# A change to a kernel

A Trainium2 kernel in Tile for eight cores. Each change is traced through the code before it is run; then its result is given, and at the end why.

## The inputs

From the reference program:

~~~python
kernel_name = 'mk_decoder_postln_d1_seqx_r8_92580d'
~~~

The reference program's inputs, by name, type and shape, before any split over the cores:

~~~text
x: bfloat16 [32, 56, 128]
ctx_1024: bfloat16 [32, 1500, 128]
L0_attn_w_qkv: bfloat16 [128, 384]
L0_attn_proj_matrix: bfloat16 [16, 8, 32]
L0_attn_w_out: bfloat16 [128, 128]
L0_attn_b_out: bfloat16 [128]
L0_xattn_Wq: bfloat16 [128, 128]
L0_xattn_bq: bfloat16 [128]
L0_xattn_Wk: bfloat16 [128, 128]
L0_xattn_bk: bfloat16 [128]
L0_xattn_Wv: bfloat16 [128, 128]
L0_xattn_bv: bfloat16 [128]
L0_xattn_Wo: bfloat16 [128, 128]
L0_xattn_bo: bfloat16 [128]
L0_ffn_W1: bfloat16 [128, 512]
L0_ffn_b1: bfloat16 [512]
L0_ffn_quantum_phases: bfloat16 [512]
L0_ffn_quantum_weights_real: bfloat16 [512]
L0_ffn_quantum_weights_imag: bfloat16 [512]
L0_ffn_W2: bfloat16 [512, 128]
L0_ffn_b2: bfloat16 [128]
~~~

## The kernel

This version passes the check below. Parts that the changes do not touch are left out, as marked.

~~~python
import contextlib
import numpy as np
import ml_dtypes
import concourse.bass as bass
from concourse import mybir
BF = mybir.dt.bfloat16
F32 = mybir.dt.float32
ACT = mybir.ActivationFunctionType
ALU = mybir.AluOpType
ENG = mybir.EngineType
NQ = 56
NB = 4
KC = 125
NC = 12
TP = 2
EPS = 1e-5
MAGIC = 12582912.0
TWO_PI = float(2.0 * np.pi)
SCALE = float(1.0 / np.sqrt(8.0))
def input_shard_spec():
    core = ("core_a", "core_b", "hbm")
    return {"x": (core, None, None), "ctx_1024": (core, None, None)}
def _constants():
# ... lines 24 to 26 left out
    pmask = (p // 8 == np.arange(16)[None]).astype(np.float32)
    hmask = (p % 64 // 8 == np.arange(8)[None]).astype(np.float32)
    eps = np.float32(1e-8)
    parts = []
# ... lines 31 to 35 left out
    zep[0:3] = np.array(parts)[:, None]
    return np.concatenate([ident, kvmask, pmask, zep, hmask], 1).astype(ml_dtypes.bfloat16)
def _selections():
    m = np.arange(64)
    sel = np.zeros((128, 4, 64))
    for s in range(2):
        mine = m[m // 8 % 2 == s]
        sel[32 * (mine // 16) + mine % 16, s, mine] = 1
        sel[32 * (mine // 16) + 16 + mine % 16, 2 + s, mine] = 1
    return sel.reshape(128, 256).astype(ml_dtypes.bfloat16)
def kernel(tc, ins, outs):
# ... lines 47 to 51 left out
    with contextlib.ExitStack() as es:
        one = es.enter_context(tc.tile_pool(name="one", bufs=1))
        wk = es.enter_context(tc.tile_pool(name="wk", bufs=3))
        pp = es.enter_context(tc.tile_pool(name="pp", bufs=5))
        ps_o = es.enter_context(tc.tile_pool(name="ps_o", bufs=1, space=bass.MemoryType.PSUM))
        ps_m = es.enter_context(tc.tile_pool(name="ps_m", bufs=3, space=bass.MemoryType.PSUM))
        head = es.enter_context(contextlib.ExitStack())
        ps_h = head.enter_context(tc.tile_pool(name="ps_h", bufs=4, space=bass.MemoryType.PSUM))
        es.enter_context(tc.manual_schedule(engines={ENG.PE, ENG.Activation, ENG.DVE, ENG.Pool, ENG.SP}))
        tiles = []
        def mtile(shape, dtype, tag, name):
            tiles.append(name)
            return ps_m.tile(shape, dtype, tag=tag, name=name)
        def mm(o, l, r, start=True, stop=True, **kw):
            return nc.tensor.matmul(o, l, r, start=start, stop=stop, skip_group_check=True, **kw)
        def mmc(o, l, r, start=True, stop=True):
            m = l.shape[-1]
            for j in range(0, m, 32):
                e = min(j + 32, m)
                mm(o[j:e], l[:, j:e], r, start, stop)
        def vcopy(o, i):
            return nc.vector.tensor_copy(out=o, in_=i)
        def acopy(o, i):
            return nc.scalar.copy(out=o, in_=i)
        def flat(t):
            return t.rearrange("p a b -> p (a b)")
        xt = one.tile([128, 2, 128], BF, name="xt")
        nc.vector.memset(xt[:], 0.0)
        xv = x.rearrange("(a b) n d -> b n a d", b=2)
        csa = one.tile([128, 216], BF, name="csa")
        ident, kvmask, pmask = csa[:, 0:128], csa[:, 128:160], csa[:, 160:176]
        zep, hmask = csa[:, 176:208], csa[:, 208:216]
        wqkv = one.tile([128, 384], BF, name="wqkv")
        proj = one.tile([128, 32], BF, name="proj")
        wraw = one.tile([128, 4, 128], BF, name="wraw")
        wout = one.tile([128, 128], BF, name="wout")
        w1 = one.tile([128, 512], BF, name="w1")
        w2 = one.tile([128, 4, 128], BF, name="w2")
        rows = one.tile([32, 128], BF, name="rows")
        brow = one.tile([128, 3, 128], BF, name="brow")
        b1row = one.tile([128, 512], BF, name="b1row")
        nc.vector.memset(rows[:], 0.0)
        nc.vector.memset(brow[:], 0.0)
        KEY = [0, 0, 0, 4]
        cT = [one.tile([128, 1504], BF, name=f"cT{b}") for b in range(NB)]
        kT = [one.tile([128, 1500], BF, name=f"kT{b}") for b in range(NB)]
        wT = one.tile([128, 4, 128], BF, name="wT")
        wvT, wqT, woT, wkT = (wT[:, i, :] for i in range(4))
        vv = [one.tile([128, NC, 8, 32], BF, name=f"vv{b}") for b in range(NB)]
        va = [one.tile([128, 4, 64], BF, name=f"va{b}") for b in range(NB)]
        def rows_of(b):
            return slice(64 * (b % 2), 64 * (b % 2) + NQ)
        crows = ctx.rearrange("b k d -> (b k) d")
        def load_ctx(b, lo, hi):
            r = 1500 * b - KEY[b]
            nc.sync.dma_start_transpose(out=cT[b][:, lo:hi], in_=crows[r + lo:r + hi])
        def load_w(e, i, n):
            e.dma_start(out=wraw[:, i, :], in_=ins["L0_xattn_" + n][:, :])
        nc.scalar.preload_act_table_set("natural_log_exp_and_others")
        nc.sync.dma_start(out=csa[:], in_=ca[:, :])
        nc.sync.dma_start(out=xt[0:NQ], in_=xv[0])
        nc.gpsimd.dma_start(out=xt[64:64 + NQ], in_=xv[1])
        nc.gpsimd.dma_start(out=proj[:], in_=ins["L0_attn_proj_matrix"].rearrange("h d f -> (h d) f"))
        nc.sync.dma_start(out=wqkv[:], in_=ins["L0_attn_w_qkv"][:, :])
        load_w(nc.gpsimd, 3, "Wk")
        load_w(nc.gpsimd, 0, "Wv")
        load_w(nc.gpsimd, 1, "Wq")
        nc.gpsimd.dma_start(out=brow[0:1, 0, :], in_=ins["L0_attn_b_out"][None, :])
        nc.gpsimd.dma_start(out=rows[0:1, :], in_=ins["L0_xattn_bq"][None, :])
        load_ctx(0, 0, 752)
        load_ctx(0, 752, 1504)
        nc.sync.dma_start(out=wout[:], in_=ins["L0_attn_w_out"][:, :])
        nc.sync.dma_start(out=rows[1:2, :], in_=ins["L0_xattn_bv"][None, :])
        for i, n in enumerate(("quantum_phases", "quantum_weights_real", "quantum_weights_imag")):
            nc.sync.dma_start(out=rows[4 + 4 * i:8 + 4 * i, :], in_=ins["L0_ffn_" + n].rearrange("(c p) -> c p", p=128))
        load_ctx(1, 0, 1504)
        load_w(nc.sync, 2, "Wo")
        load_ctx(2, 0, 1504)
        load_ctx(3, 0, 1504)
        nc.sync.dma_start(out=brow[0:1, 1, :], in_=ins["L0_xattn_bo"][None, :])
        nc.sync.dma_start(out=brow[0:1, 2, :], in_=ins["L0_ffn_b2"][None, :])
        for b in range(4):
            nc.gpsimd.memset(vv[b][:, :, :, 16:32], 1.0)
        for b in (2, 3):
            nc.gpsimd.memset(va[b][:], 0.0)
            nc.gpsimd.memset(va[b][rows_of(b), :, 32:64], 1.0)
        nc.gpsimd.memset(b1row[:], 0.0)
        mhalf = one.tile([128, 1], F32, name="mhalf")
        nc.vector.memset(mhalf[:], -0.5)
        magic = one.tile([128, 1], F32, name="magic")
        nc.vector.memset(magic[:], MAGIC)
        epsc = one.tile([128, 1], F32, name="epsc")
        nc.vector.memset(epsc[:], EPS)
        ones = one.tile([128, 128], BF, name="ones")
        nc.vector.memset(ones[:], 1.0)
        for b in range(2):
            nc.vector.memset(va[b][:], 0.0)
            nc.vector.memset(va[b][rows_of(b), :, 32:64], 1.0)
        x1b = one.tile([128, 2, 128], BF, name="x1b")
        x2b = one.tile([128, 2, 128], BF, name="x2b")
        x2T = one.tile([128, 2, 128], BF, name="x2T")
        frac = one.tile([128, 2, 4, 128], F32, name="frac")
        ob = one.tile([128, 2, 128], BF, name="ob")
        mine = one.tile([128, 128], BF, name="mine")
        mine2 = one.tile([NQ, 128], BF, name="mine2")
        last = one.tile([NQ, 128], BF, name="last")
        got, got1, got2 = (one.tile([NQ // TP, 8, TP * 128], BF, name=f"got{b}") for b in range(3))
        hello = one.tile([NQ // TP, 8, TP * 2], BF, name="hello")
        gotl = one.tile([NQ // TP, 8, TP * 128], BF, name="gotl")
        nc.vector.memset(x1b[:], 0.0)
        pbd = one.tile([128, 16, 32], BF, name="pbd")
        vecs = one.tile([128, 32], F32, name="vecs")
        hmf, bqm = (one.tile([128, 8], F32, name=n) for n in ("hmf", "bqm"))
        qbd = [one.tile([128, 8, NQ], BF, name=f"qbd{b}") for b in range(NB)]
        ste = [one.tile([128, 9], F32, name=f"ste{i}") for i in range(4)]
        def rstd_eps(mv, sl):
            rs = wk.tile([128, 1], F32, tag="rs", name="rse")
            nc.gpsimd.tensor_tensor(out=rs[sl], in0=mv[sl, 1:2], in1=mhalf[sl], op=ALU.pow)
            return rs
        def rstd_of(mv, sl, on_act, name):
            rs = wk.tile([128, 1], F32, tag="rs", name="rs" + name)
            if on_act:
                nc.scalar.activation(out=rs[sl], in_=mv[sl, 1:2], func=ACT.Ln, bias=epsc[sl])
                nc.scalar.activation(out=rs[sl], in_=rs[sl], func=ACT.Exp, scale=-0.5)
            else:
                nc.gpsimd.tensor_scalar(out=rs[sl], in0=mv[sl, 1:2], scalar1=EPS, scalar2=None, op0=ALU.add)
                nc.gpsimd.tensor_tensor(out=rs[sl], in0=rs[sl], in1=mhalf[sl], op=ALU.pow)
            return rs
        def stats(r, sl, name):
            st = wk.tile([128, 6], F32, tag="st", name="st" + name)
            mv = wk.tile([128, 2], F32, tag="mv", name="mv" + name)
            nc.vector.bn_stats(out=st[sl], in_=r)
            nc.vector.bn_aggr(out=mv[sl], in_=st[sl])
            return mv
        def normed(o, py, sl, mv, rs):
            return nc.vector.tensor_scalar(out=o, in0=py, scalar1=mv[sl, 0:1], scalar2=rs[sl], op0=ALU.subtract, op1=ALU.mult)
        def transpose(o, i, col):
            k, m = i.shape[0], i.shape[-1]
            idn = ident[0:k, 0:k] if k == 128 or i.base_partition() == 0 else ident[64:64 + k, 64:64 + k]
            if not col:
                return nc.tensor.transpose(o, i, idn)
            for j in range(0, m, 32):
                e = min(j + 32, m)
                nc.tensor.transpose(o[j:e], i[:, j:e], idn)
        qf = [one.tile([128, 4, 128], BF, name=f"qf{a}") for a in range(2)]
        kfs = [None, None]
        def features(a, first):
            t_ = (lambda o, i: nc.tensor.transpose(o, i, ident)) if first else (lambda o, i: transpose(o, i, True))
            m_ = mm if first else mmc
            tile, tag = (ps_h.tile, "h") if first else (mtile, "m")
            px = tile([128, 128], BF, tag=tag, name="px")
            t_(px[:], xt[:, a, :])
            xT = wk.tile([128, 128], BF, tag="xT", name="xT")
            vcopy(xT[:], px[:])
            yield 70, 150, 0
            pq = tile([128, 2, 128], F32, tag=tag, name="pq")
            m_(pq[:, 0, :], wqkv[:, 128:256], xT[:])
            m_(pq[:, 1, :], wqkv[:, 0:128], xT[:])
            pv = tile([128, 128], F32, tag=tag, name="pv")
            m_(pv[:], xT[:], wqkv[:, 256:384])
            kqT = wk.tile([128, 2, 128], BF, tag="kqT", name="kqT")
            cp = acopy if first else vcopy
            cp(kqT[:], pq[:])
            for b in (2 * a, 2 * a + 1):
                s = rows_of(b)
                cp(va[b][s, :, 0:32], pv[s].rearrange("p (c j) -> p c j", c=4))
            yield 200, 750, 0
            ke = wk.tile([128, 512], BF, tag="ke", name="ke")
            kr = wk.tile([128, 512], BF, tag="kr", name="kr")
            qe = wk.tile([128, 4, 128], BF, tag="qe", name="qe")
            if first:
                pk = [ps_h.tile([128, 256], F32, tag="h", name="pk") for i in range(2)]
                for i in range(2):
                    mm(pk[i][:], kqT[:, 0, :], flat(pbd[:, 8 * i:8 * i + 8, :]))
            else:
                pk = tile([128, 512], F32, tag=tag, name="pk")
                m_(pk[:], kqT[:, 0, :], flat(pbd[:]))
                nc.scalar.activation(out=ke[:], in_=pk[:], func=ACT.Exp)
                yield 260, 0, 1500
                nc.vector.tensor_scalar(out=ke[:], in0=ke[:], scalar1=1.0, scalar2=None, op0=ALU.min)
                nc.vector.scalar_tensor_tensor(out=kr[:], in0=pk[:], scalar=1.0, in1=ke[:], op0=ALU.add, op1=ALU.max)
            pf = tile([128, 4, 128], F32, tag=tag, name="pf")
            for c in range(4):
                m_(pf[:, c, :], flat(pbd[:, 4 * c:4 * c + 4, :]), kqT[:, 1, :])
            if first:
                for i in range(2):
                    ci = slice(256 * i, 256 * i + 256)
                    nc.scalar.activation(out=ke[:, ci], in_=pk[i][:], func=ACT.Exp)
                    nc.vector.tensor_scalar(out=kr[:, ci], in0=pk[i][:], scalar1=0.0, scalar2=None, op0=ALU.max)
                nc.vector.tensor_scalar(out=ke[:], in0=ke[:], scalar1=1.0, scalar2=None, op0=ALU.min)
            ws = (slice(0, 64), slice(64, 128)) if first else (slice(0, 128),)
            for w in ws:
                nc.scalar.activation(out=qe[:, :, w], in_=pf[:, :, w], func=ACT.Exp)
            kfs[a] = (ke, kr) if first else (kr,)
            yield 270, 950, 600
            for w in ws:
                nc.vector.tensor_scalar(out=qe[:, :, w], in0=qe[:, :, w], scalar1=1.0, scalar2=None, op0=ALU.min)
                nc.vector.scalar_tensor_tensor(out=qf[a][:, :, w], in0=pf[:, :, w], scalar=1.0, in1=qe[:, :, w],
                                               op0=ALU.add, op1=ALU.max)
                yield 0, 950, 0
        def attend(b, first):
            a, h, sl = b // 2, 64 * (b % 2), rows_of(b)
            w = sl
            tile, tag = (ps_h.tile, "h") if first else (mtile, "m")
            m_ = mm if first else mmc
            pkv = tile([128, 8, 32], F32, tag=tag, name="pkv")
            for c in range(4):
                for i, f in enumerate(kfs[a]):
                    m_(flat(pkv[:, 2 * c:2 * c + 2, :]), f[:, 128 * c:128 * c + 128], va[b][:, c, :],
                       i == 0 and (not first or c == 0), i == len(kfs[a]) - 1)
            km = wk.tile([128, 8, 32], BF, tag="kvm", name="kvm")
            nc.vector.tensor_tensor(out=km[:], in0=pkv[:], in1=kvmask.unsqueeze(1).broadcast_to([128, 8, 32]),
                                    op=ALU.mult)
            yield 140, 340, 0
            pa = tile([128, 2, NQ], F32, tag=tag, name="pa")
            for c in range(4):
                mm(pa[32 * c:32 * c + 32, 1, :], zep, ones[:, 0:NQ], True, False)
            for t in (1, 0):
                for c in range(4):
                    mm(pa[32 * c:32 * c + 32, t, :], km[:, 2 * c + t, :], qf[a][:, c, w], False, True)
            zr = wk.tile([128, NQ], F32, tag="zr", name="zr")
            nc.vector.reciprocal(out=zr[:], in_=pa[:, 1, :])
            aT = wk.tile([128, NQ], BF, tag="aT", name="aT")
            nc.vector.tensor_tensor(out=aT[:], in0=pa[:, 0, :], in1=zr[:], op=ALU.mult)
            if first:
                py = tile([128, 128], F32, tag=tag, name="py")
                m_(py[sl], ones[:, 0:NQ], brow[:, 0, :], True, False)
                m_(py[sl], ident[:, sl], xt[:, a, :], False, False)
            yield 110, 680, 0
            if not first:
                py = tile([128, 128], F32, tag=tag, name="py")
                m_(py[sl], ones[:, 0:NQ], brow[:, 0, :], True, False)
                m_(py[sl], ident[:, sl], xt[:, a, :], False, False)
            m_(py[sl], aT[:], wout[:], False, True)
            mv = stats(py[sl], sl, "a")
            rs = rstd_of(mv, sl, first, "a")
            x1T = wk.tile([128, NQ], BF, tag="x1T", name="x1T")
            if first:
                yc = wk.tile([128, 128], BF, tag="yc", name="yca")
                dg = wk.tile([128, NQ], BF, tag="dg", name="dga")
                nc.vector.tensor_scalar(out=yc[sl], in0=py[sl], scalar1=mv[sl, 0:1], scalar2=None, op0=ALU.subtract)
                nc.vector.tensor_scalar(out=dg[sl], in0=ident[sl, sl], scalar1=rs[sl], scalar2=None, op0=ALU.mult)
                yield
                pt = tile([128, NQ], F32, tag=tag, name="pt")
                mm(pt[:], yc[sl], dg[sl])
                vcopy(x1T[:], pt[:])
                yield
                pq = [tile([128, NQ], F32, tag=tag, name=f"pq{i}") for i in range(2)]
                for i in (1, 0):
                    mm(pq[i][:], wqT, x1T[:])
                nc.vector.scalar_tensor_tensor(out=qbd[b][:, 0:5], in0=pq[0][:].unsqueeze(1).broadcast_to([128, 5, NQ]), scalar=vecs[:, 0:1],
                                               in1=hmask[:, 0:5].unsqueeze(2).broadcast_to([128, 5, NQ]), op0=ALU.add, op1=ALU.mult)
                for j in range(5, 8):
                    nc.scalar.activation(out=qbd[b][:, j], in_=pq[1][:], func=ACT.Identity, scale=hmf[:, j:j + 1], bias=bqm[:, j:j + 1])
                normed(x1b[sl, a, :], py[sl], sl, mv, rs)
                yield
                return
            yield 210, 400, 850
            normed(x1b[sl, a, :], py[sl], sl, mv, rs)
            yield 0, 320, 0
            pt = tile([128, 128], BF, tag=tag, name="pt")
            transpose(pt[:], x1b[:, a, :], True)
            vcopy(x1T[:], pt[:, sl])
            yield
            pq = tile([128, NQ], F32, tag=tag, name="pq")
            m_(pq[:], wqT, x1T[:])
            nc.vector.scalar_tensor_tensor(out=qbd[b][:], in0=pq[:].unsqueeze(1).broadcast_to([128, 8, NQ]), scalar=vecs[:, 0:1],
                                           in1=hmask.unsqueeze(2).broadcast_to([128, 8, NQ]), op0=ALU.add, op1=ALU.mult)
            yield
        def context(b, c):
            return cT[b][:, KEY[b] + KC * c:KEY[b] + KC * c + KC]
        def score(o, b, u, k, q, start=True, stop=True):
            h = slice(64 * u, 64 * u + 64)
            return mm(o, kT[b][h, k], flat(qbd[b][h, q]), start, stop)
        def keys(b, first):
            for g in range(3):
                p = (ps_h.tile if first else mtile)([128, 500], F32, tag="h" if first else "m", name="pk")
                (mm if first else mmc)(p[:], wkT, cT[b][:, KEY[b] + 500 * g:KEY[b] + 500 * g + 500])
                (acopy if first else vcopy)(kT[b][:, 500 * g:500 * g + 500], p[:])
                yield
        def values(b, first):
            for g in range(3):
                p = mtile([128, 4, 128], F32, tag="m", name="pvv")
                for c in range(4):
                    (mm if first else mmc)(p[:KC, c, :], context(b, 4 * g + c), wvT)
                (acopy if first else vcopy)(vv[b][:KC, 4 * g:4 * g + 4, :, 0:16],
                                            p[:KC].rearrange("k c (g d) -> k c g d", d=16))
                yield 270, 600, 0
        turnb = one.tile([128, 4, NQ], F32, name="turnb")
        recs = one.tile([128, 48 + NQ], F32, name="recs")
        nc.gpsimd.memset(recs[:], 1.0)
        cl = one.tile([128, 48 + NQ], F32, name="cl")
        good = one.tile([128, 48 + NQ], BF, name="good")
        def clip(w):
            nc.vector.tensor_scalar(out=cl[:, w], in0=recs[:, w], scalar1=1e25, scalar2=1e-25, op0=ALU.min, op1=ALU.max)
        def compare(w):
            nc.vector.tensor_tensor(out=good[:, w], in0=cl[:, w], in1=recs[:, w], op=ALU.is_equal)
        def after(b, po):
            a, h, sl = b // 2, 64 * (b % 2), rows_of(b)
            oc = wk.tile([128, 4, NQ], BF, tag="oc", name="oc")
            vcopy(flat(oc[:]), po)
            yield 0, 350, 0
            pot = mtile([128, 4, 4, 32], BF, tag="m", name="pot")
            for i in range(4):
                transpose(pot[sl, 2 * (i % 2) + i // 2].rearrange("p a b -> p (a b)"), oc[:, i, :], True)
# ... lines 357 to 359 left out
            for s in range(2):
                nc.vector.tensor_tensor(out=o5[:, :, :, s, :], in0=pot[sl, 2 * s:2 * s + 2, :, 8 * s:8 * s + 8],
                                        in1=rec[sl, 2 * s:2 * s + 2].unsqueeze(3).broadcast_to([NQ, 2, 4, 8]), op=ALU.mult)
            yield 270, 700, 0
            pt = mtile([128, 128], BF, tag="m", name="pto")
            transpose(pt[:], ob[:, a, :], True)
            oT = wk.tile([128, NQ], BF, tag="oT", name="oT")
            nc.vector.tensor_scalar(out=oT[:], in0=pt[:, sl], scalar1=vecs[:, 1:2], scalar2=None, op0=ALU.add)
            yield 70, 200, 0
            py = mtile([128, 128], F32, tag="m", name="pyx")
            m_ = mmc
            m_(py[sl], ones[:, 0:NQ], brow[:, 1, :], True, False)
            m_(py[sl], ident[:, sl], x1b[:, a, :], False, False)
            m_(py[sl], oT[:], woT, False, True)
# ... lines 374 to 377 left out
            yield 0, 320, 0
            pt = mtile([128, 128], BF, tag="m", name="ptx")
            transpose(pt[:], x2b[:, a, :], True)
            vcopy(x2T[:, a, sl], pt[:, sl])
            yield 70, 100, 0
            ph = mtile([128, 4, NQ], F32, tag="m", name="ph")
            for c in range(4):
                cs = slice(128 * c, 128 * c + 128)
                m_(ph[:, c, :], w1[:, cs], x2T[:, a, sl], True, True)
            t = wk.tile([128, 4, NQ], F32, tag="t", name="t")
            n = wk.tile([128, 4, NQ], F32, tag="n", name="n")
            e = nc.gpsimd
            nc.vector.scalar_tensor_tensor(out=t[:], in0=ph[:], scalar=0.1 / TWO_PI, in1=turnb[:], op0=ALU.mult, op1=ALU.add)
            e.tensor_scalar(out=n[:], in0=t[:], scalar1=MAGIC, scalar2=MAGIC, op0=ALU.add, op1=ALU.subtract)
            e.tensor_tensor(out=frac[:, a, :, sl], in0=t[:], in1=n[:], op=ALU.subtract)
            if b == 2:
# ... lines 394 to 396 left out
        def after_last(b, po):
            a, sl = b // 2, rows_of(b)
            oc = [wk.tile([128, 2, NQ], BF, tag=f"oc{r}", name=f"oc{r}") for r in range(2)]
            pv = po.rearrange("p (r s n) -> p r s n", r=2, s=2)
            vcopy(oc[0][:], pv[:, 0])
            vcopy(oc[1][:], pv[:, 1])
            py = ps_t.tile([128, 128], F32, tag="t", name="pyx")
            mm(py[sl], ones[:, 0:NQ], brow[:, 1, :], True, False)
            mm(py[sl], bvb[:], woT, False, False)
            mm(py[sl], ident[:, sl], x1b[:, a, :], False, False)
            yield
            pn = mtile([128, 2, NQ], F32, tag="m", name="pn")
            for r in range(2):
                for t in (1, 0):
# ... lines 411 to 415 left out
            oT = wk.tile([128, NQ], BF, tag="oT", name="oT")
            nc.vector.tensor_tensor(out=oT[:], in0=pn[:, 0, :], in1=rec, op=ALU.mult)
            yield
            mm(py[sl], oT[:], woT, False, True)
            nc.vector.bn_stats(out=ste[3][sl, 0:6], in_=py[sl])
            yield
            mv = wk.tile([128, 2], F32, tag="mv", name="mvx")
# ... lines 423 to 425 left out
            ph = [mtile([128, 2, NQ], F32, tag="m", name="ph0"), ps_o.tile([128, 512], F32, tag="o", name="ph1")[:, 0:2 * NQ].rearrange("p (c n) -> p c n", c=2)]
            for k in range(2):
                for i in range(2):
                    mm(ph[k][:], ident, turns[:, i, 2 * k:2 * k + 2].unsqueeze(2).broadcast_to([128, 2, NQ]), i == 0, False)
            yield
            yc = wk.tile([128, 128], BF, tag="yc", name="yc")
            dg = wk.tile([128, NQ], BF, tag="dg", name="dg")
            nc.vector.tensor_scalar(out=yc[sl], in0=py[sl], scalar1=mv[sl, 0:1], scalar2=None, op0=ALU.subtract)
            nc.vector.tensor_scalar(out=dg[sl], in0=ident[sl, sl], scalar1=rs[sl], scalar2=None, op0=ALU.mult)
            yield
            pt = mtile([128, NQ], F32, tag="m", name="ptx")
            mm(pt[:], yc[sl], dg[sl])
            vcopy(x2T[:, a, sl], pt[:])
            yield
            for c in range(4):
                mm(ph[c // 2][:, c % 2, :], w1s[:, 128 * c:128 * c + 128], x2T[:, a, sl], False, True)
            yield
            n = [wk.tile([128, 2, NQ], F32, tag=f"n{k}", name=f"n{k}") for k in range(2)]
            nc.vector.tensor_scalar(out=n[0][:], in0=ph[0][:], scalar1=MAGIC, scalar2=None, op0=ALU.add)
            nc.scalar.activation(out=n[1][:], in_=ph[1][:], func=ACT.Identity, bias=magic[:])
            nc.scalar.activation(out=x2b[sl, a, :], in_=yc[sl], func=ACT.Copy, scale=rs[sl])
            yield
            for k in range(2):
# ... lines 449 to 451 left out
        fl = one.tile([1, 1], mybir.dt.int32, name="fl")
        def count():
            clip(slice(48, 48 + NQ))
            yield
            compare(slice(48, 48 + NQ))
            yield
            pc = mtile([128, 48 + NQ], F32, tag="m", name="pc")
            mm(pc[0:1, :], ones[:, 0:1], good[:])
            yield
            nc.vector.tensor_reduce(out=fl[:], in_=pc[0:1, :], axis=mybir.AxisListType.X, op=ALU.min)
            yield
        pbm = one.tile([128, 896], BF, name="pbm")
        ocm = one.tile([128, 4, NQ], BF, name="ocm")
        mx = one.tile([112, 8, 3], F32, name="mx")
        mxs = one.tile([112, 8], F32, name="mxs")
        mxb = one.tile([112, 16], BF, name="mxb")
        hsel = one.tile([16, 8], BF, name="hsel")
        recm = one.tile([128, 4, 4], F32, name="recm")
        neg = one.tile([16, KC], BF, name="neg")
        bd = one.tile([16, 8, 112], BF, name="bd")
        oTm = one.tile([128, NQ], BF, name="oTm")
        stm = one.tile([128, 6], F32, name="stm")
        mvm = one.tile([128, 2], F32, name="mvm")
        rsm = one.tile([128, 1], F32, name="rsm")
        tm, nm = (one.tile([128, 4, NQ], F32, name=n) for n in ("tm", "nm"))
        def with_max():
            p0, p1, p2 = ps = [ps_t.tile([128, 512], F32, tag="t", name="pmx") for _ in range(3)]
            v, s, p, order = nc.vector, nc.scalar, nc.tensor, tc.alloc_semaphore("order")
            X = mybir.AxisListType.X
            used = [p0, p1, p2, pbm, ocm, mx, mxs, mxb, hsel, neg, bd, oTm, stm, mvm, rsm, tm, nm, csa, wT, w1, vecs, recm, ones,
                    brow, turnb, epsc, x1b, x2b, x2T, ob, frac] + qbd + kT + vv
            stages = []
            def on(e, *work):
                stages.append((e, work))
            def rowmax(b, h):
                hs = slice(64 * (h // 4), 64 * (h // 4) + 64)
                on(p, *[lambda g=g: mm(ps[g][:112, 0:500], flat(qbd[b][hs, 2 * (h % 4):2 * (h % 4) + 2]),
                                       kT[b][hs, 500 * g:500 * g + 500]) for g in range(3)])
                on(v, *[lambda g=g: v.tensor_reduce(out=mx[:, h, g:g + 1], in_=ps[g][:112, 0:500], axis=X, op=ALU.max)
                        for g in range(3)])
            def chunk_scores(b, c):
                for u in range(2):
                    score(ps[u][:KC, 0:448], b, u, slice(KC * c, KC * c + KC), slice(0, 8), True, False)
                    i = mm(ps[u][:KC, 0:448], neg[:], flat(bd[:, 4 * u:4 * u + 4]), False, True)
                return i
            def chunk(b, c):
                on(p, lambda: chunk_scores(b, c))
                on(s, *[lambda u=u: s.activation(out=pbm[:KC, 448 * u:448 * u + 448], in_=ps[u][:KC, 0:448], func=ACT.Exp, scale=SCALE)
                        for u in range(2)])
                on(p, lambda: products_av(b, c, p2, pbm))
            def row(b):
# ... lines 503 to 505 left out
                on(v, lambda: v.tensor_reduce(out=mxs[:], in_=mx[:], axis=X, op=ALU.max))
                on(v, lambda: vcopy(mxb[:, 0:8], mxs[:]))
                on(v, lambda: v.tensor_tensor(out=mxs[:], in0=mxs[:], in1=mxb[:, 0:8], op=ALU.subtract))
                on(v, lambda: vcopy(mxb[:, 8:16], mxs[:]))
                on(p, lambda: mm(p0[0:16, 0:112], mxb[:], ident[0:112, 0:112]))
                on(v, lambda: v.tensor_tensor(out=bd[:], in0=p0[0:16, 0:112].unsqueeze(1).broadcast_to([16, 8, 112]),
                                              in1=hsel.unsqueeze(2).broadcast_to([16, 8, 112]), op=ALU.mult))
                for c in range(NC):
                    chunk(b, c)
                on(v, lambda: vcopy(flat(ocm[:]), p2[:, 0:224]))
                pot = p0[:].rearrange("p (k j d) -> p k j d", k=4, j=4)
                at = [128 * (2 * (i % 2) + i // 2) for i in range(4)]
# ... lines 518 to 520 left out
                on(v, *[lambda i=i: v.tensor_tensor(out=o5[:, :, :, i, :], in0=pot[sl, 2 * i:2 * i + 2, :, 8 * i:8 * i + 8],
                                                    in1=recm[sl, 2 * i:2 * i + 2].unsqueeze(3).broadcast_to([NQ, 2, 4, 8]),
                                                    op=ALU.mult) for i in range(2)])
                on(p, lambda: mm(p1[:, 0:NQ], ob[sl, a, :], ident[sl, sl]))
                on(v, lambda: v.tensor_scalar(out=oTm[:], in0=p1[:, 0:NQ], scalar1=vecs[:, 1:2], scalar2=None, op0=ALU.add))
                on(p, lambda: mm(p0[sl, 0:128], ones[:, 0:NQ], brow[:, 1, :], True, False),
                   lambda: mm(p0[sl, 0:128], ident[:, sl], x1b[:, a, :], False, False),
                   lambda: mm(p0[sl, 0:128], oTm[:], woT, False, True))
                on(v, lambda: v.bn_stats(out=stm[sl], in_=p0[sl, 0:128]))
                on(v, lambda: v.bn_aggr(out=mvm[sl], in_=stm[sl]))
                on(s, lambda: s.activation(out=rsm[sl], in_=mvm[sl, 1:2], func=ACT.Ln, bias=epsc[sl]))
                on(s, lambda: s.activation(out=rsm[sl], in_=rsm[sl], func=ACT.Exp, scale=-0.5))
                on(v, lambda: normed(x2b[sl, a, :], p0[sl, 0:128], sl, mvm, rsm))
                on(p, lambda: mm(p1[:, 0:NQ], x2b[sl, a, :], ident[sl, sl]))
                on(v, lambda: vcopy(x2T[:, a, sl], p1[:, 0:NQ]))
                ph = p0[:, 0:4 * NQ].rearrange("p (c n) -> p c n", c=4)
                for c in range(4):
                    cs = slice(128 * c, 128 * c + 128)
                    on(p, lambda c=c, cs=cs: mm(ph[:, c, :], w1[:, cs], x2T[:, a, sl], True, True))
                on(v, lambda: v.scalar_tensor_tensor(out=tm[:], in0=ph, scalar=0.1 / TWO_PI, in1=turnb[:], op0=ALU.mult, op1=ALU.add))
                on(v, lambda: v.tensor_scalar(out=nm[:], in0=tm[:], scalar1=MAGIC, scalar2=MAGIC, op0=ALU.add, op1=ALU.subtract))
                on(v, lambda: v.tensor_tensor(out=frac[:, a, :, sl], in0=tm[:], in1=nm[:], op=ALU.subtract))
            on(v, lambda: v.memset(neg[:], -1.0))
            on(v, lambda: v.tensor_tensor(out=hsel[:], in0=ident[0:16, 0:8], in1=ident[0:16, 8:16], op=ALU.add))
            for b in range(NB):
                row(b)
            with tc.tile_critical(name="with_max", done={(order, len(stages)): used}):
                for k, (e, work) in enumerate(stages):
                    if k:
                        e.wait_ge(order, k)
# ... lines 551 to 553 left out
        turn = one.tile([128, 4], F32, name="turn")
        tmp = one.tile([128, 4], F32, name="tmp")
        sc = one.tile([128, 2, 4], F32, name="sc")
        wrs, wis = (one.tile([128, 4], F32, name=n) for n in ("wrs", "wis"))
        turns = one.tile([128, 2, 4], BF, name="turns")
        b1c = one.tile([128, 4], F32, name="b1c")
        sel = one.tile([128, 4, 64], BF, name="sel")
        w1s = one.tile([128, 512], BF, name="w1s")
        bvb = one.tile([128, NQ], BF, name="bvb")
        def phases():
            p = nc.gpsimd
            p.tensor_scalar(out=turn[:], in0=vecs[:, 4:8], scalar1=1.0 / TWO_PI, scalar2=None, op0=ALU.mult)
            p.tensor_scalar(out=tmp[:], in0=turn[:], scalar1=MAGIC, scalar2=MAGIC, op0=ALU.add, op1=ALU.subtract)
            p.tensor_tensor(out=sc[:, 0, :], in0=turn[:], in1=tmp[:], op=ALU.subtract)
            p.tensor_scalar(out=sc[:, 1, :], in0=sc[:, 0, :], scalar1=0.25, scalar2=None, op0=ALU.add)
            p.tensor_scalar(out=tmp[:], in0=sc[:, 1, :], scalar1=MAGIC, scalar2=MAGIC, op0=ALU.add, op1=ALU.subtract)
            p.tensor_tensor(out=sc[:, 1, :], in0=sc[:, 1, :], in1=tmp[:], op=ALU.subtract)
            p.tensor_scalar(out=tmp[:], in0=vecs[:, 12:16], scalar1=0.1, scalar2=None, op0=ALU.mult)
            p.tensor_tensor(out=wrs[:], in0=vecs[:, 8:12], in1=tmp[:], op=ALU.mult)
            p.tensor_tensor(out=wis[:], in0=vecs[:, 12:16], in1=tmp[:], op=ALU.mult)
        def biased():
            pb1 = mtile([128, 4], F32, tag="m", name="pb1")
            mmc(pb1[0:32, 0:1], w2[:, 3, 0:32], ones[:, 0:1])
            for c in range(4):
                mmc(pb1[:, c:c + 1], b1row[:, 128 * c:128 * c + 128], ones[:, 0:1])
            vcopy(b1c[:], pb1[:])
            nc.vector.tensor_scalar(out=w1s[:], in0=w1[:], scalar1=0.1 / TWO_PI, scalar2=None, op0=ALU.mult)
            vcopy(bvb[:], vecs[:, 1:2].broadcast_to([128, NQ]))
            p = nc.gpsimd
            p.tensor_scalar(out=b1c[:], in0=b1c[:], scalar1=0.1 / TWO_PI, scalar2=None, op0=ALU.mult)
            p.tensor_tensor(out=turn[:], in0=sc[:, 0, :], in1=b1c[:], op=ALU.add)
            p.tensor_copy(out=turnb[:], in_=turn[:].unsqueeze(2).broadcast_to([128, 4, NQ]))
            p.tensor_copy(out=turns[:, 0, :], in_=turn[:])
            p.tensor_tensor(out=turn[:], in0=turn[:], in1=turns[:, 0, :], op=ALU.subtract)
            p.tensor_copy(out=turns[:, 1, :], in_=turn[:])
            yield
        def load_vecs():
            pv = mtile([128, 32], BF, tag="m", name="pvec")
            nc.tensor.transpose(pv[:], rows[:], ident[0:32, 0:32])
            vcopy(vecs[:], pv[:])
            vcopy(hmf[:], hmask)
            nc.vector.tensor_scalar(out=bqm[:], in0=hmask, scalar1=vecs[:, 0:1], scalar2=None, op0=ALU.mult)
        junk = ps_o.tile([128, 512], F32, tag="o", name="junk")
        def warm(n):
            for _ in range(n):
                mm(junk[:, 0:64], ones[:], ones[:, 0:64])
        f0, s0, s1 = features(0, True), attend(0, True), attend(1, False)
        v0, k0 = values(0, True), keys(0, True)
        warm(40)
        next(f0)
        for i in range(2):
            hs = slice(8 * i, 8 * i + 8)
            nc.vector.tensor_tensor(
                out=pbd[:, hs], in0=proj[:].unsqueeze(1).broadcast_to([128, 8, 32]),
                in1=pmask[:, hs].unsqueeze(2).broadcast_to([128, 8, 32]), op=ALU.mult)
        warm(9)
        next(f0)
        warm(9)
        next(f0)
        for i, j in ((3, 4), (0, 2)):
            pw = mtile([128, 2, 128], BF, tag="m", name="pw")
            for k in range(i, j):
                nc.tensor.transpose(pw[:, k - i, :], wraw[:, k, :], ident)
            acopy(wT[:, i:j], pw[:, 0:j - i])
        next(f0)
        next(s0)
        next(k0)
        next(k0)
        next(s0)
        next(f0)
        next(k0)
        next(v0)
        load_vecs()
        next(s0)
        next(v0)
        next(v0)
        warm(12)
        next(s0)
        warm(8)
        next(s0)
        pw = mtile([128, 128], BF, tag="m", name="pwo")
        nc.tensor.transpose(pw[:], wraw[:, 2, :], ident)
        vcopy(woT, pw[:])
        phases()
        head.close()
        main = es.enter_context(contextlib.ExitStack())
        ps_s = main.enter_context(tc.tile_pool(name="ps_s", bufs=2, space=bass.MemoryType.PSUM, reuse_waits="tile"))
        AV_, S_, E_ = 223, 310, 800
        FEATURES = [(70, 150, 0, 1), (200, 750, 0, 2), (260, 0, 0, 1, 478), (270, 800, 0, 1, 478), (0, 820, 0, 0)]
        ATTEND = [(140, 340, 0, 1), (110, 680, 0, 1), (210, 400, 900, 1), (0, 320, 0, 0), (70, 100, 0, 1), (30, 560, 0, 1)]
        KEYS = [(260, 585, 0, 1)] * 3
        VALUES = [(270, 600, 0, 1)] * 3
        AFTER = [(0, 350, 0, 0), (270, 700, 0, 1), (70, 200, 0, 1), (210, 400, 900, 1), (0, 320, 0, 0), (70, 100, 0, 1),
                 (130, 320, 0, 1)]
        side = []
        clock = {"pe": 0, "dve": 0, "act": 0, "start": 0}
        free = [0, 0, 0]
        FAR = 10 ** 9
        def add(g, costs, dls, ready=0):
            side.append({"g": g, "c": list(costs), "d": list(dls), "t": ready, "held": []})
        def begin(e):
            t = max(clock["pe"], e["t"])
            n = e["c"][0][3]
            return max(t, sorted(free)[n - 1]) if n else t
# ... lines 658 to 683 left out
        def step():
            clock["start"] = max(clock["act"], clock["pe"] + 190)
            clock["act"] = clock["start"] + E_
            clock["pe"] += AV_
            while True:
                end = max(clock["act"], clock["start"] + E_) - 190 - S_ + 40
                able = [e for e in side if begin(e) + e["c"][0][0] <= end]
                if not able:
                    break
                part(min(able, key=lambda e: e["d"][0]))
        def scores(prev):
            clock["pe"] = max(clock["pe"], prev + 60) + S_
        def finish(i):
            while True:
                due = [e for e in side if e["d"][0] <= i]
                if not due:
                    break
                part(min(due, key=lambda e: begin(e)))
        def by(last, n, gap=1.0):
            return [last - gap * (n - 1 - i) for i in range(n)]
        def both(f, *more):
            yield from f
            for m in more:
                add(*m, clock["dve"])
        def clears():
            for t in (ob, x2b):
# ... lines 710 to 720 left out
            yield
        nc.sync.dma_start(out=b1row[0:1, :], in_=ins["L0_ffn_b1"][None, :])
        nc.sync.dma_start(out=w1[:], in_=ins["L0_ffn_W1"][:, :])
        nc.sync.dma_start(out=w2[:], in_=ins["L0_ffn_W2"].rearrange("(c p) d -> p c d", p=128))
        nc.gpsimd.dma_start(out=flat(sel[:]), in_=cb[:, :])
        add(s1, ATTEND, by(11, 6))
        add(keys(1, False), KEYS, (10, 14, 18))
        add(biased(), [(20, 500, 0, 1)], (21,), 12000)
        add(values(1, False), VALUES, (13, 17, 21))
        add(clears(), [(0, 300, 0, 0)] * 3, (11, 12, 20))
        add(both(features(1, False), (attend(2, False), ATTEND, by(22, 6, 1.3)), (attend(3, False), ATTEND, by(34, 6, 1.5))),
            FEATURES, by(12, 5))
        for b in (2, 3):
            add(values(b, False), VALUES, [12 * b + k for k in (1, 5, 9)])
            add(keys(b, False), KEYS, [12 * b + k for k in (-2, 2, 6)])
        pend = []
        cur = [None]
        def products_av(b, c, po, pt_):
            for r in range(2):
                for j in range(4):
                    g = 4 * r + j
                    i = mm(po[32 * j:32 * j + 32, 112 * r:112 * r + 112], vv[b][:KC, c, g, :], pt_[:KC, 112 * g:112 * g + 112],
                       c == 0 and r == 0, c == NC - 1)
            return i
        def flush():
            b, c, pt_ = pend.pop(0)
            if c == 0:
                cur[0] = ps_o.tile([128, 512], F32, tag="o", name=f"po{b}")
            po = cur[0][:, 0:224]
            products_av(b, c, po, pt_)
            if b == NB - 1 and c > 2:
                mm(cur[0][0:32, 384:512], ones[:, 0:32], ones[:], False, True)
            if c == NC - 1 and b < NB - 1:
                g = after(b, po)
                add(g, AFTER, by(12 * b + 26, 7, 1.5), clock["pe"] + 190)
        for b in range(NB):
            for c in range(NC):
                finish(12 * b + c)
                s = ps_s.tile([128, 2, 512], F32, tag="s", name="s")
                pb = pp.tile([128, 896], BF, tag="p", name="p")
# ... lines 761 to 763 left out
                nc.scalar.activation(out=pb[:KC].rearrange("p (u k) -> p u k", u=2), in_=s[:KC, :, 0:448],
                                     func=ACT.Exp, scale=SCALE)
                pend.append((b, c, pb))
                if len(pend) > 2:
# ... lines 768 to 774 left out
        ps_t = es.enter_context(tc.tile_pool(name="ps_t", bufs=4, space=bass.MemoryType.PSUM, reuse_waits="tile"))
        sn = one.tile([128, 2, 4], F32, name="sn")
        av = one.tile([128, 4], F32, name="av")
        dA = one.tile([128, 4, 128], BF, name="dA")
        sb = one.tile([128, 2, 4, 128], BF, name="sb")
        def sines(a, w, c=slice(0, 4), scale=TWO_PI):
            nc.scalar.activation(out=sb[:, a, c, w], in_=frac[:, a, c, w], func=ACT.Sin, scale=scale)
        def ffn(a, w, o, st, tile, tag, parts):
            n = w.stop - w.start
            sl = slice(0, n)
            k = 4 // parts
            pz = [ps_t.tile([128, k, n], F32, tag="t", name="pz") for _ in range(parts)]
            for c in range(4):
                cs = slice(128 * c, 128 * c + 128)
                mm(pz[c // k][:, c % k, :], b1row[:, cs], ones[:, 0:n], c % k == 0, False)
                mm(pz[c // k][:, c % k, :], w1[:, cs], x2T[:, a, w], False, False)
            yield
            ab = wk.tile([128, 4, 128], BF, tag="ab", name="ab")
# ... lines 793 to 805 left out
            mv = wk.tile([128, 2], F32, tag="mv", name="mve")
# ... lines 807 to 813 left out
        def broadcast(k, o, i):
            return cc.remote_dma_broadcast_einops(o, i, remote_sem=cc.sems[k], repeat="R (q t) f -> S q R (t f)", sizes={"t": TP})
        ov = out.rearrange("(r a b) (q t) d -> b a q r (t d)", a=2, b=2, t=TP)
        pace = one.tile([1, 1], F32, name="pace")
        def store(e, b, i):
            e.dma_start(out=ov[b % 2, b // 2], in_=i)
# ... lines 820 to 824 left out
        def forwards(tile, tag):
            return (ffn(0, w0, mine[:], ste[0], tile, tag, 2), ffn(1, w2_, mine2[:], ste[1], ps_t.tile, "t", 1),
                    ffn(1, w3, last[:], ste[2], tile, tag, 2))
        def amplitude(c):
            if c == 3:
                return nc.vector.tensor_scalar(out=dA[:, c, :], in0=ident, scalar1=av[:, c:c + 1], scalar2=None, op0=ALU.mult)
            return nc.scalar.activation(out=dA[:, c, :], in_=ident, func=ACT.Copy, scale=av[:, c:c + 1])
        g3, (f0, f2, f3), cn = after_last(3, cur[0][:, 0:224]), forwards(mtile, "m"), count()
# ... lines 833 to 907 left out
~~~

## The check

Each version is built for the chip and then run in the instruction-level simulator with its race detector on. The run must end, and the outputs must be finite and agree with the reference within bounds. A version can fail by a data race, a semaphore race, a deadlock, NaN or inf, wrong values, a read of memory that it has not written, or a refusal by the build. The simulator fills memory that was never written with NaN and refuses most reads of bytes that still belong to an earlier tile. Tile gives a tile its slot at its first write; tiles of one tag take their slots in the order in which the code first writes them, while other ready work may be reordered; a deadlock over slots is found when the kernel is built. The race detector takes semaphore waits and drains, with what follows from them, as order. Queue order serves between TensorE's matmuls and transposes, except in the row-tile case below; on another engine it does not order a compute instruction's write after an earlier compute instruction's read, whatever the distance. It also counts as data races, when nothing orders them, two engines on one PSUM bank and 32-partition quadrant, reads included; two matmuls from different row tiles of one tiling mode into one bank and quadrant; and two Pool instructions in which different Q7 cores both read or both write the same 16 partitions, the cores being counted from each operand's start partition. A wait on an engine's compute instruction covers its earlier compute instructions. Most reads of SBUF or PSUM bytes last written under another tensor's name are refused, padding included.

## Change 1, to the kernel above

~~~diff
--- before.py
+++ after.py
@@ -110,7 +110,7 @@
         nc.scalar.preload_act_table_set("natural_log_exp_and_others")
         nc.sync.dma_start(out=csa[:], in_=ca[:, :])
         nc.sync.dma_start(out=xt[0:NQ], in_=xv[0])
-        nc.gpsimd.dma_start(out=xt[64:64 + NQ], in_=xv[1])
+        nc.sync.dma_start(out=xt[64:64 + NQ], in_=xv[1])
         nc.gpsimd.dma_start(out=proj[:], in_=ins["L0_attn_proj_matrix"].rearrange("h d f -> (h d) f"))
         nc.sync.dma_start(out=wqkv[:], in_=ins["L0_attn_w_qkv"][:, :])
         load_w(nc.gpsimd, 3, "Wk")
@@ -161,7 +161,7 @@
         nc.vector.memset(x1b[:], 0.0)
         pbd = one.tile([128, 16, 32], BF, name="pbd")
         vecs = one.tile([128, 32], F32, name="vecs")
-        hmf, bqm = (one.tile([128, 8], F32, name=n) for n in ("hmf", "bqm"))
+        hmf = one.tile([128, 8], F32, name="hmf")
         qbd = [one.tile([128, 8, NQ], BF, name=f"qbd{b}") for b in range(NB)]
         ste = [one.tile([128, 9], F32, name=f"ste{i}") for i in range(4)]
         def rstd_eps(mv, sl):
@@ -244,7 +244,9 @@
                 nc.scalar.activation(out=qe[:, :, w], in_=pf[:, :, w], func=ACT.Exp)
             kfs[a] = (ke, kr) if first else (kr,)
             yield 270, 950, 600
-            for w in ws:
+            for k, w in enumerate(ws):
+                if k:
+                    vcopy(hmf[:], hmask)
                 nc.vector.tensor_scalar(out=qe[:, :, w], in0=qe[:, :, w], scalar1=1.0, scalar2=None, op0=ALU.min)
                 nc.vector.scalar_tensor_tensor(out=qf[a][:, :, w], in0=pf[:, :, w], scalar=1.0, in1=qe[:, :, w],
                                                op0=ALU.add, op1=ALU.max)
@@ -290,19 +292,22 @@
                 yc = wk.tile([128, 128], BF, tag="yc", name="yca")
                 dg = wk.tile([128, NQ], BF, tag="dg", name="dga")
                 nc.vector.tensor_scalar(out=yc[sl], in0=py[sl], scalar1=mv[sl, 0:1], scalar2=None, op0=ALU.subtract)
+                yield
                 nc.vector.tensor_scalar(out=dg[sl], in0=ident[sl, sl], scalar1=rs[sl], scalar2=None, op0=ALU.mult)
-                yield
+                pq = [tile([128, NQ], F32, tag=tag, name=f"pq{i}") for i in range(2)]
+                for i in (1, 0):
+                    mm(pq[i][:], rows[0:1, :], ones[0:1, 0:NQ], True, False)
                 pt = tile([128, NQ], F32, tag=tag, name="pt")
                 mm(pt[:], yc[sl], dg[sl])
                 vcopy(x1T[:], pt[:])
                 yield
-                pq = [tile([128, NQ], F32, tag=tag, name=f"pq{i}") for i in range(2)]
                 for i in (1, 0):
-                    mm(pq[i][:], wqT, x1T[:])
-                nc.vector.scalar_tensor_tensor(out=qbd[b][:, 0:5], in0=pq[0][:].unsqueeze(1).broadcast_to([128, 5, NQ]), scalar=vecs[:, 0:1],
-                                               in1=hmask[:, 0:5].unsqueeze(2).broadcast_to([128, 5, NQ]), op0=ALU.add, op1=ALU.mult)
-                for j in range(5, 8):
-                    nc.scalar.activation(out=qbd[b][:, j], in_=pq[1][:], func=ACT.Identity, scale=hmf[:, j:j + 1], bias=bqm[:, j:j + 1])
+                    mm(pq[i][:], wqT, x1T[:], False, True)
+                nc.vector.tensor_tensor(out=qbd[b][:, 0:6], in0=pq[0][:].unsqueeze(1).broadcast_to([128, 6, NQ]),
+                                        in1=hmask[:, 0:6].unsqueeze(2).broadcast_to([128, 6, NQ]), op=ALU.mult)
+                for j in (6, 7):
+                    nc.scalar.activation(out=qbd[b][:, j], in_=pq[1][:], func=ACT.Copy, scale=hmf[:, j:j + 1])
+                yield
                 normed(x1b[sl, a, :], py[sl], sl, mv, rs)
                 yield
                 return
@@ -591,8 +596,6 @@
             pv = mtile([128, 32], BF, tag="m", name="pvec")
             nc.tensor.transpose(pv[:], rows[:], ident[0:32, 0:32])
             vcopy(vecs[:], pv[:])
-            vcopy(hmf[:], hmask)
-            nc.vector.tensor_scalar(out=bqm[:], in0=hmask, scalar1=vecs[:, 0:1], scalar2=None, op0=ALU.mult)
         junk = ps_o.tile([128, 512], F32, tag="o", name="junk")
         def warm(n):
             for _ in range(n):
@@ -620,19 +623,20 @@
         next(k0)
         next(k0)
         next(s0)
-        next(f0)
+        next(v0)
+        next(s0)
         next(k0)
-        next(v0)
-        load_vecs()
-        next(s0)
         next(v0)
         next(v0)
         warm(12)
         next(s0)
         warm(8)
         next(s0)
+        next(f0)
         pw = mtile([128, 128], BF, tag="m", name="pwo")
         nc.tensor.transpose(pw[:], wraw[:, 2, :], ident)
+        load_vecs()
+        next(s0)
         vcopy(woT, pw[:])
         phases()
         head.close()
~~~

### Trace

1. The hunks, in order.
   - `xt[64:64 + NQ]` is loaded from the SP queue instead of the Pool queue. Buffer: `xt`.
   - `bqm` is gone. `hmf`, [128, 8] F32, stays.
   - `features`: on the second trip of `for k, w in enumerate(ws)`, `vcopy(hmf[:], hmask)` is added.
   - `attend`, first path: a yield falls between `yc` and `dg`. The two `pq` tiles move ahead of `pt` (tag "h") and get a K=1 matmul of `rows[0:1, :]` with `ones[0:1, 0:NQ]`. The `wqT` matmuls accumulate onto it. The DVE part covers heads 0 to 5, and ACT covers 6 and 7 with `ACT.Copy` and `scale=hmf[:, j:j + 1]`. A yield is added before `normed`.
   - `load_vecs` loses the writes of `hmf` and `bqm`.
   - The driver: `next(v0)` and `next(s0)` move up, the late `next(f0)` moves behind the fifth `next(s0)`, and `load_vecs()` moves behind `pwo`. A sixth `next(s0)` follows.

2. The DMA move. The two loads write partitions 0:56 and 64:120, after `nc.vector.memset(xt[:], 0.0)`. The ranges are disjoint, and Tile inserts the waits for memset before load and load before transpose. No wait relied on the Pool queue. It closes.

3. The bias matmul. `rows[0:1, :]` is [1, 128] and `ones[0:1, 0:NQ]` is [1, 56], both BF16 from partition 0, so the output is [128, 56], 224 bytes per partition in one bank. Row 0 of `rows` is written by the memset and then by the load of `bq`; `ones` by its memset. With start true the first matmul clears the bits of that bank over all four quadrants, as the Trainium skill's PSUM page states. The second, `mm(pq[i][:], wqT, x1T[:], False, True)`, adds to the same columns. `pq[0]` and `pq[1]` are separate tiles, so neither clears the other's bits. The sum is Wq·x plus bq, then multiplied by `hmask`, as before. This closes by value.

4. Split of the heads. DVE writes `qbd[b][:, 0:6]`, and ACT writes 6 and 7. All eight are covered. DVE reads `pq[0]` and ACT reads `pq[1]`, in different banks. `vecs` is no longer read in this path. Its other printed early users, `phases()` and the later attends among them, come after the moved `load_vecs()`. Closed.

5. Which `next` runs what? For `f0 = features(0, True)` the yields are: 1 after `xT`; 2 after `kqT` and `va`; 3 after the `qe` exponentials (the 260 yield belongs to the other branch); 4 after the loop trip k=0, columns 0:64; 5 after trip k=1, columns 64:128. Four `next(f0)` stand before the first `next(s0)`. The fifth now stands after the fifth `next(s0)`.
   For `s0` the yields are: 1 after `km`; 2 after `aT` and the start of `py`; 3 after `yc`; 4 after `dg`, both bias matmuls, `pt` and `x1T`; 5 after `qbd`; 6 after `normed`.
   The driver gives s0#1, k0, k0, s0#2, v0, s0#3, k0, v0, v0, warm, s0#4, warm, s0#5, f0#5, pwo, `load_vecs`, s0#6.

6. Does `attend` need the late half of `qf[0]`? For b=0, `w = sl` is 0:56, inside columns 0:64 of f0#4. Closed. But f0#5 still reads `pf[:, :, w]` with w = 64:128, in `nc.vector.scalar_tensor_tensor(out=qf[a][:, :, w], in0=pf[:, :, w], ...`. So `pf`, a tile of tag "h", now lives until after s0#5.

7. Slots of tag "h": `bufs=4`, one bank each (4 + 3 + 1 = 8 banks with `ps_m` and `ps_o`). The first writes in code order are px, pq, pv, pk, pk, pf, then pkv, pk (k0), pk (k0), pa, py, pk (k0, third), pq1, pq0, pt.
   Up to s0#3: pkv is released by `km`, each k0 pk by its `acopy`, pa by `aT`. With pf held, three slots rotate among these, and that works.
   At s0#4: pf is held for f0#5. py is held for `normed(x1b[sl, a, :], py[sl], sl, mv, rs)` in s0#6. The third k0 pk is released by its copy. pq1 and pq0 take the last two slots. That is 4 of 4. Then `pt = tile([128, NQ], F32, tag=tag, name="pt")` with `mm(pt[:], yc[sl], dg[sl])` needs a fifth.

8. Can any of the four be released before `pt`?
   - pq1 and pq0: their readers need the `wqT` matmuls, which need `x1T`, which is copied from `pt`. Never before.
   - py: `normed` is on DVE after the `qbd` op, which needs `pq[0]`. Not before in DVE order.
   - pf: its last reader is in f0#5 on DVE, behind `vcopy(x1T[:], pt[:])` and the `qbd` op in code order. The kernel enters `tc.manual_schedule(engines={ENG.PE, ENG.Activation, ENG.DVE, ENG.Pool, ENG.SP})`, which by its name keeps each engine's code order. Then DVE waits for `pt`, while `pt` waits for DVE's later read of pf: a cycle.
   Before the change the count was py, pt, pq1, pq0 = 4, with pf already released by the earlier f0#5. That fits exactly, so the constant 4 is consistent with the passing version.

9. Is `hmf` written before its read? Its only printed write is now in f0#5, trip k=1. Its reader, `scale=hmf[:, j:j + 1]` for j = 6, 7, is in s0#5, which comes first in code. So the read has no earlier write: a second fault, a read of memory never written. It lies behind `pt` in code order.

10. Tag "m", 3 slots: pw, pw, three pvv, pwo, pvec. Each is released by its own copy, and values(0) reads `wvT` written by the loop before it. `pvec` is written before the `vcopy` of `woT` releases pwo, which needs only two slots. Closed.

11. Weighing. Two faults stand. The slot cycle at `pt` is met when the kernel is built, before the simulator could meet the unwritten `hmf`. It is certain if DVE keeps code order; were f0#5's reads hoisted, the cycle would open and the `hmf` read would remain as the failure. The forecast is a deadlock over the four "h" slots, with the unwritten read as the next candidate.

Verdict before the run: it deadlocks (chance of passing: 2 in 100).

### Result

The version deadlocked.

~~~text
concourse.bass_interp.DeadlockException: Deadlock detected!
Tile pt_437 (needed by I-438, InstMatmult from kernel.py::66) is waiting for a slot of tag 'h' of pool 'ps_h' (bufs=4); all of that tag's slots are held by pf_329, pq0_433, pq1_434, py_384.
If the tiles on a line above must be live at the same time, raise bufs= for their tag or give some of them another tag.
Core 0, ins I-439, InstTensorCopy from kernel.py::73 deadlocked waiting for instruction I-438, InstMatmult from kernel.py::66 to complete in instruction I-439
Core 0, ins I-440, InstMatmult from kernel.py::66 deadlocked waiting for instruction I-438, InstMatmult from kernel.py::66 to start in instruction I-440
Core 0, ins I-441, InstMatmult from kernel.py::66 deadlocked waiting for instruction I-440, InstMatmult from kernel.py::66 to start in instruction I-441
Core 0, ins I-448, InstMatmult from kernel.py::66 deadlocked waiting for instruction I-439, InstTensorCopy from kernels/tile_own_e9d4a385bac
~~~

## Trying a fix

Steps 7 and 8 found it: `pt_437`, needed by I-438, lacks an "h" slot because `pf_329`, `pq0_433`, `pq1_434` and `py_384` hold all four. I-439 is the `x1T` copy. The fifth `next(f0)` must precede the fourth `next(s0)`, which also mends step 9's `hmf` read.

~~~diff
--- before.py
+++ after.py
@@ -629,9 +629,9 @@
         next(v0)
         next(v0)
+        next(f0)
         warm(12)
         next(s0)
         warm(8)
         next(s0)
-        next(f0)
         pw = mtile([128, 128], BF, tag="m", name="pwo")
         nc.tensor.transpose(pw[:], wraw[:, 2, :], ident)
~~~

The last reads of `pf` now precede `dg` on DVE, so at `pt` the holders are `py`, `pq1`, `pq0` and `pt`: 4 of 4. `hmf` is written before the ACT copies of heads 6 and 7. Until then `pf` shares the tag only with tiles freed by earlier copies. The remaining risk is the K=1 bias matmul followed by a K=128 one in the same bank; it weighs little. Chance of passing: 88 in 100.

The patched version passed the check.

The run confirms that the moved `next(f0)` suffices; the patched version was not run on a chip. It cures both faults, but no run isolates the `hmf` one. It gives up finishing `features` behind the fifth `next(s0)`. "must precede" is too strong: `pt` on tag "m" together with an earlier `hmf` copy would be another place to mend. "only with tiles freed by earlier copies" is false: `py` stays live until `normed`.

## Why change 1 failed

A slot is released only after all accesses of its tile; the build's list of held tiles bears this out. Before the change the last read of `pf` came earlier, and `pt` was copied into `x1T` before either `pq` was first written, so of these tiles at most three had to be live at once. The second rule: for most reads, memory must be written first; for `hmf` the first read is in the fifth `next(s0)`.

On a chip. The build stops while the instructions are being ordered, so no program exists and nothing reaches a chip.

The trace in hindsight. One side remark in step 8 is false: for the version before the change it counts `py`, `pt`, `pq1` and `pq0` as four that fit exactly. There the `pq` matmuls read `x1T`, so `pt` was done with before they wrote, and three slots were enough. The forecast does not rest on that remark. Steps 7 and 8 decided it. Step 8 took DVE's code order from the name `manual_schedule`; the result fits that. The second fault, of step 9, is in the code, but the build stopped first, so its own outcome is not run.

To carry over. When a reorder allocates tiles earlier or delays a generator step under a manual schedule, recount the live tiles of each tag at every first write, including those whose last reader was moved later, and check that each moved write still precedes its reads.
